# Conditioned transformer block: causal ALiBi attention and top-2 mixture-of-experts feed-forward

A Trainium2 kernel in raw Bass, and a series of changes to it. Each change is traced through the code, then its result is given.

The kernel runs 16 heads as four groups of four; each group walks 36 steps over four 512-token chunks. TensorE makes a first pass of scores into `b1`, whose maxima VectorE reduces, then a second pass into the three-bank ring `b2`, which ScalarE exponentiates into `probs` for the value products in `pv`. The sync engine fills the two `aug` buffers alternately and carries the softmax sums through DRAM for inversion, while Pool scales and adds the group outputs. During and after the last group the tokens are projected, normalised, routed to two of eight experts, scattered to tiles, run through the expert layers and gathered back. Every engine runs its own in-order program, and explicit semaphores order all work between engines.

## The inputs

The reference program's inputs, by name, type and shape:

~~~text
L0_attn_x: float32 [1, 2048, 128]
L0_attn_W_attn: float32 [128, 384]
L0_attn_b_attn: float32 [384]
L0_attn_W_proj: float32 [128, 128]
L0_attn_b_proj: float32 [128]
L0_ffn_router_w: float32 [8, 128]
L0_ffn_w1: float32 [8, 512, 128]
L0_ffn_w2: float32 [8, 128, 512]
L0_ffn_expert_scale: float32 [8]
L0_c: float32 [1, 128]
L0_wmod: float32 [128, 768]
~~~

## The kernel

This version passes the check below. Parts that the changes do not touch are left out, as marked.

~~~python
from contextlib import ExitStack
import numpy as np
import concourse.bass as bass
from concourse import mybir
T, C, H, D = 2048, 128, 16, 8
P = 128
NT = T // P
CW = 512
NC_ = T // CW
TPC = CW // P
HG = 4
G = H // HG
E, F, TOPK = 8, 512, 2
FC = F // P
EPS = 1e-5
BIG = -1e30
PAIRS = HG // 2
HALF = P // 2
PRODUCTS = 6
ALIBI0 = PRODUCTS * D
MAX0 = ALIBI0 + 4
ROWS1, ROWS2 = MAX0, MAX0 + 3
STEPS = [(j, kbs) for j in range(NC_) for kbs in [[kb] for kb in range(TPC * j)] + [[TPC * j], [TPC * j + 1, TPC * j + 3], [TPC * j + 2]]]
NSTEP = len(STEPS)
START = [[s[0] for s in STEPS].index(j) for j in range(NC_)] + [NSTEP]
def task_rows(j, c):
    return [(r,) for r in range(TPC)] if c < j else [(0, 1), (2,), (3,)]
TASKS = [(j, c, rs, b) for j in range(NC_) for c in range(j + 1) for rs in task_rows(j, c) for b in range(PAIRS)]
NTASK = len(TASKS)
TSTART = [[t[0] for t in TASKS].index(j) for j in range(NC_)] + [NTASK]
SETTLE, AHEAD = 4, 6
SETTLE0, AHEAD0 = 2, 8
RING1, RING2 = 4, 3
SLOTS = 2
def width(j, sb):
    return CW - P * max(0, sb - TPC * j)
def value_parts(j, kbs):
    parts, at_ = [], 0
    for kb in kbs:
        w = width(j, kb)
        for c in range(CW - w, CW, P):
            parts.append((kb, at_ + c - (CW - w), c, c + P))
        at_ += w
    halves = []
    for piece in (parts[:len(parts) // 2], parts[len(parts) // 2:]):
        joined = []
        for kb, a, c0, c1 in piece:
            if joined and joined[-1][0] == kb:
                joined[-1] = (kb, joined[-1][1], joined[-1][2], c1)
            else:
                joined.append((kb, a, c0, c1))
        halves.append(joined)
    return halves
VALUE_PARTS = [value_parts(j, kbs) for j, kbs in STEPS]
PASS2 = [HG * sum(width(j, kb) for kb in kbs) for j, kbs in STEPS]
PASSED = [sum(PASS2[:p]) for p in range(NSTEP + 1)]
LEAD = max(TSTART[j + 1] + SETTLE + AHEAD - NTASK * PASSED[START[j]] // PASSED[NSTEP] for j in range(NC_))
# ... lines 58 to 74 left out
PLAN = {first: plan(first) for first in (True, False)}
def turns(p, first, last):
    found = []
    for u in range(2 * NC_ if not last else NC_):
        settled = TSTART[u % NC_ + 1] + NTASK * (u // NC_) + (SETTLE0 if first and u < NC_ else SETTLE)
        if first and u == 0:
            at = -1
        elif settled <= (0 if first else LEAD):
            continue
        else:
            steps = [q for q in range(NSTEP) if PLAN[first][q][-1] >= settled]
            if not steps:
                continue
            at = steps[0]
        if at == p:
            found.append(u)
    return found
SUMS_OUT, SUMS_IN, INVERT, INVERSE_OUT, INVERSE_IN = 3, 4, 8, 9, 10
SCALE_AT = [13, 14, 20, 21]
TABLES_AT, EMPTY_AT, BLANK_AT = 5, [6, 7, 8, 9], 11
BLANKS = 16 * -(-(TOPK * NT + 3 * (E - 1)) // NT)
BIAS_AT = [28, 30, 32, 34]
STACK_AT = {True: [START[1], START[1] + 2, START[1] + 4, START[1] + 6], False: [0, 5, 7, 11]}
LAST_OUT, LAST_IN, LAST_INVERT, LAST_BACK, LAST_INVERSE = [5, 11], [6, 12], [INVERT, 14], [9, 15], [10, 16]
LAST_SCALE = {13: 0, 18: 1}
DEVIATION_AT = {19: 0, 22: 1}
PROJECT = {16: 0, 19: 1, 24: 2}
TURN = {19: 0, 22: 1, 28: 2}
LOGITS = {21: 0, 23: 1, 29: 2}
ROUTE_EXP = {(22, 4): (0, 0), (24, 4): (1, 0), (27, 4): (0, 1), (30, 2): (2, 0), (31, 4): (1, 1), (35, 4): (2, 1)}
COUNT = {25: 0, 33: 1}
PARTS = [(0, TPC), (TPC, 3 * TPC), (3 * TPC, NT)]
NPART = len(PARTS)
PART_OF = [k for k, (n0, n1) in enumerate(PARTS) for n in range(n0, n1)]
NTILES = [TOPK * (n1 - n0) + E - 1 for n0, n1 in PARTS]
MOST = max(NTILES)
BASE = [sum(NTILES[:k]) for k in range(NPART + 1)]
TILES = BASE[NPART]
TILE_PART = [k for k in range(NPART) for _ in range(NTILES[k])]
DEEP = 4
W1_AT = [21, 22, 23, 24, 25, 26, 27, 28]
PAUSE = 512
ROWS_DEEP, OUT_DEEP = 6, 8
STORE_BEHIND = 6
LATE_PROJECT, LATE_RESIDUAL, LATE_TOKENS, LATE_TURN, LATE_LOGITS, LATE_KEEP = 3, 4, 6, 7, 9, 10
LATE_ROUTE = {10: 0, 12: 1, 13: 2, 14: 3, 15: 4, 21: 5}
LATE_EXP = {11: 0, 16: 1}
LATE_COUNT, LATE_PLACE = 16, {17: 0, 18: 1, 19: 2}
JOIN_AT = {27: 0, 28: 1, 29: 2, 30: 3, 44: 4, 46: 5, 48: 6, 50: 7, 52: 8}
STORE_AT = {36: 0}
SEND_BREAK = 8
def take(e, s, n):
    e.wait_ge(s, n)
    e.sem_inc(s, -n)
class Own:
    def __init__(self, e, s):
        self.e, self.s, self.n = e, s, 0
    def inc(self, ins):
        self.n += 1
        ins.then_inc(self.s, 1)
        return self.n
    def wait(self, n=None):
        self.e.wait_ge(self.s, self.n if n is None else n)
    def reset(self):
        self.wait()
        self.e.sem_inc(self.s, -self.n)
        self.n = 0
def build(nc, a):
    fp32, bf16, fp32r = mybir.dt.float32, mybir.dt.bfloat16, mybir.dt.float32r
    ALU, ACT, AX = mybir.AluOpType, mybir.ActivationFunctionType, mybir.AxisListType
    ds = bass.ds
    with ExitStack() as ctx:
        def sb(name, shape, dt=fp32):
            return ctx.enter_context(nc.sbuf_tensor(name, shape, dt))
        def under(name, shape, dt=fp32):
            with nc.sbuf_tensor(name, shape, dt) as t:
                return t
        def sem(name):
            return ctx.enter_context(nc.semaphore(name))
# ... lines 154 to 236 left out
        spot = sb("spot", [P, 2, 2 * TPC, E])
        spot_f = sb("spot_f", [P, 2, 2 * TPC])
        spots = sb("spots", [P, TOPK, NT], mybir.dt.uint32)
        weight = sb("weight", [P, TOPK, NT])
        xt = sb("xt", [P, ROWS_DEEP, C])
        old0, old1 = (x[:, :, :, :].rearrange("p a b t -> p (a b t)").bitcast(fp32) for x in (aug0, aug1))
        w1T = old0[:, 0:E * F]
        w1s = inverse[:, :].rearrange("p (k f) -> p k f", k=DEEP)
        hTt = sb("hTt", [P, 2, P])
        hst = sb("hst", [P, 2, FC, P])
        yt = old1[:, 0:OUT_DEEP * C].rearrange("p (k c) -> p k c", c=C)
        yfin = raw[:, :, :].rearrange("p a t -> p (a t)").rearrange("p (n k c) -> p n k c", k=TOPK, c=C)
        b1 = ctx.enter_context(nc.psum_tensor("b1", [P, RING1, CW], fp32))
        b2 = ctx.enter_context(nc.psum_tensor("b2", [P, RING2, CW], fp32))
        pv = ctx.enter_context(nc.psum_tensor("pv", [P, CW], fp32))
        q_dram = nc.dram_tensor("q_scratch", (P, PRODUCTS, T), bf16, kind="Internal").ap()
        sums_dram = nc.dram_tensor("sums_scratch", (HG, T), fp32, kind="Internal").ap()
        last_sums = nc.dram_tensor("last_sums", (2, HG, CW), fp32, kind="Internal").ap()
        last_back = nc.dram_tensor("last_back", (2, HG, CW), fp32, kind="Internal").ap()
        inverse_dram = nc.dram_tensor("inverse_scratch", (HG, T), fp32, kind="Internal").ap()
        slot_dram = nc.dram_tensor("slot_scratch", (TILES * P, C), fp32, kind="Internal").ap()
        y_dram = nc.dram_tensor("y_scratch", (TILES * P, C), fp32, kind="Internal").ap()
        k_dram = nc.dram_tensor("k_scratch", (P, PRODUCTS, T), bf16, kind="Internal").ap()
# ... lines 260 to 275 left out
        rows_s, rows_in = sem("rows_s"), [sem("rows_in0"), sem("rows_in1")]
        pv_done, yT_s, yn_s = sem("pv_done"), sem("yT_s"), sem("yn_s")
        v_used, v_ready = sem("v_used"), sem("v_ready")
        masks_s = sem("masks_s")
        wp_s = sem("wp_s")
        sums_out, sums_in, invert_s, inverse_out, inverse_in = (sem(n) for n in ("sums_out", "sums_in", "invert_s", "inverse_out", "inverse_in"))
        last_out, last_in, last_s, last_back_out = (sem(n) for n in ("last_out", "last_in", "last_s", "last_back_out"))
        last_inverse_in = [sem("last_inverse_in0"), sem("last_inverse_in1")]
        pj_ps, x2_s = sem("pj_ps"), sem("x2_s")
        lraw_s = sem("lraw_s")
        tables_s, empty_s, blank_out = sem("tables_s"), sem("empty_s"), sem("blank_out")
        both_s, count_ps, place_s, sent_in = sem("both_s"), sem("count_ps"), sem("place_s"), [sem(f"sent_in{k}") for k in range(NPART)]
        xt_in, w1_in = [sem(f"xt_in{k}") for k in range(ROWS_DEEP)], sem("w1_in")
        w1s_s, tT_ps, tT_s, up_ps, silu_s, down_ps, yt_s = (sem(n) for n in ("w1s_s", "tT_ps", "tT_s", "up_ps", "silu_s", "down_ps", "yt_s"))
        y_out = [sem(f"y_out{k}") for k in range(OUT_DEEP)]
        y_in = [sem(f"y_in{n}") for n in range(NT)]
        joined = sem("joined")
        lg_ps, lg_s, pe_s, d_s, ed_s = sem("lg_ps"), sem("lg_s"), sem("pe_s"), sem("d_s"), sem("ed_s")
        stored = sem("stored")
        x_v = a["x"].rearrange("(n p) c -> p n c", p=P)
# ... lines 296 to 299 left out
            for piece in pieces_:
                half = piece // 2
                rows_ = slice(HALF * half, HALF * half + ALIBI0)
                for aug, dram in [((q_aug, q_dram), (k_aug, k_dram))[piece % 2]]:
                    src = dram.rearrange("(g b s d) p t -> g s (d p) b t", b=PAIRS, s=2, d=D)
                    e.dma_start(aug[buf][rows_, :, t0:t1], src[g, half, :, :, t0:t1]).then_inc(done, 16)
        def load_alibi(e, g, buf, done):
            for half in range(2):
                rows_ = slice(HALF * half + ALIBI0, HALF * half + MAX0)
                for k, aug in enumerate((q_aug, k_aug)):
                    src = a["alibi"][k].rearrange("r (g b s) t -> g s r b t", b=PAIRS, s=2)
                    e.dma_start(aug[buf][rows_, :, :], src[g, half]).then_inc(done, 16)
        def send_rows(e, u, buf, halves=(0, 1)):
            t0 = (u % NC_) * CW
            for half in halves:
                for b in range(PAIRS):
                    row, n = HALF * half + MAX0, 3 * (PAIRS * half + b)
                    e.dma_start(q_aug[buf][row:row + 3, b, t0:t0 + CW], rows[n:n + 3, u % 2, :]).then_inc(rows_in[u % 2], 16)
        def unit_y(j):
            return yn[:, j * CW:(j + 1) * CW]
        def raw_y(g, j):
            return raw[:, g % 2, j * CW:(j + 1) * CW]
        def last_part(q):
            return sums[:, T // 32 + q * CW // 32:T // 32 + (q + 1) * CW // 32]
        def tile_outs(j):
            return [(k, 16 * len(range(k, j, OUT_DEEP))) for k in range(OUT_DEEP) if j > k]
        def shared(u, first):
            return first and u < NC_
        @block.sync
        def _(sp):
# ... lines 330 to 338 left out
            def constant_rows(k):
                load_alibi(sp, k, k, const_in[k])
                for half in range(2):
                    sp.dma_start(k_aug[k][HALF * half + MAX0:HALF * half + ROWS2, :, :], a["ones3"][:, 0:PAIRS, :]).then_inc(const_in[k], 16)
            constant_rows(0)
            for c in range(NC_ + 1):
                if c < NC_:
                    sp.wait_ge(piece_s, 2 * (c + 1))
                    t = slice(c * CW, (c + 1) * CW)
                    q_p, k_p = pieces[:, c % 2, 0, :, :], pieces[:, c % 2, 1, :, :]
                    sp.dma_start(q_dram[:, 0:3, t], q_p[:, 0:1, :].to_broadcast([P, 3, CW])).then_inc(piece_out[c], 16)
                    sp.dma_start(q_dram[:, 3:5, t], q_p[:, 1:2, :].to_broadcast([P, 2, CW])).then_inc(piece_out[c], 16)
                    sp.dma_start(q_dram[:, 5:6, t], q_p[:, 2:3, :]).then_inc(piece_out[c], 16)
                    sp.dma_start(k_dram[:, 0:3, t], k_p).then_inc(piece_out[c], 16)
# ... lines 353 to 357 left out
            def group(g, first, last):
                for p in range(-1, NSTEP):
# ... lines 360 to 364 left out
                    if p in STACK_AT[first] and not last:
# ... lines 366 to 368 left out
                        else:
                            sp.wait_ge(exp_done, HG * (NSTEP * g + p))
                        load_stack(sp, g + 1, (g + 1) % 2, 0, NC_, aug_in, [piece])
                        if piece == 3 and not first:
# ... lines 373 to 383 left out
                    if last and p in LAST_OUT:
                        q = LAST_OUT.index(p)
                        sp.wait_ge(yT_s, NC_ * g + q + 1)
                        for h in range(HG):
                            sp.dma_start(last_sums[q, h:h + 1, :], raw[32 * h:32 * h + 1, g % 2, q * CW:(q + 1) * CW]).then_inc(last_out, 16)
                    if last and p in LAST_IN:
                        q = LAST_IN.index(p)
                        sp.wait_ge(last_out, 16 * HG * (q + 1))
                        sp.dma_start(last_part(q), last_sums[q].rearrange("h (p t) -> (h p) t", t=CW // 32)).then_inc(last_in, 16)
                    if g and p == SUMS_IN:
                        sp.wait_ge(sums_out, 16 * HG * g)
# ... lines 395 to 398 left out
                    if last and p in LAST_BACK:
                        q = LAST_BACK.index(p)
                        sp.wait_ge(last_s, q + 1)
                        sp.dma_start(last_back[q].rearrange("h (p t) -> (h p) t", t=CW // 32), last_part(q)).then_inc(last_back_out, 16)
                    if g and p == INVERSE_IN:
                        sp.wait_ge(inverse_out, 16 * g)
                        if g == 1:
                            sp.wait_ge(tables_s, 1)
                        else:
                            sp.wait_ge(yn_s, NC_ * (g - 1))
                        for h in range(HG):
                            row = 32 * h + D * (g - 1)
                            sp.dma_start(inverse[row:row + D, :], inverse_dram[h:h + 1, :].to_broadcast([D, T])).then_inc(inverse_in, 16)
                    if last and p in LAST_INVERSE:
                        q = LAST_INVERSE.index(p)
                        sp.wait_ge(last_back_out, 16 * (q + 1))
                        for h in range(HG):
                            row = 32 * h + D * g
                            sp.dma_start(last_inverse[row:row + D, q * CW:(q + 1) * CW], last_back[q, h:h + 1, :].to_broadcast([D, CW])).then_inc(last_inverse_in[q], 16)
                    for u in turns(p, first, last):
                        take(sp, rows_s, 1)
                        send_rows(sp, u, (g + u // NC_) % 2, (0,) if shared(u, first) else (0, 1))
                    if last and p in W1_AT:
                        n0 = W1_AT.index(p) * E * F // len(W1_AT)
                        n1 = n0 + E * F // len(W1_AT)
                        sp.wait_ge(exp_done, HG * (NSTEP * g + p))
                        sp.dma_start(w1T[:, n0:n1], a["w1T"][:, n0:n1]).then_inc(w1_in, 16)
            group(0, True, False)
            for h in range(HG):
                for g in range(G):
                    row = 32 * h + D * g
                    sp.dma_start(wproj[row:row + D, :], a["wproj"][32 * h:32 * h + D, g, :]).then_inc(proj_in, 16)
            sp.dma_start(bproj[:, :], a["wproj"][D:D + 1, 0, :].to_broadcast([P, C])).then_inc(proj_in, 16)
            group(1, False, False)
            sp.dma_start(w2T[:, :, :], a["w2T"]).then_inc(late_in, 16)
            group(2, False, False)
            group(3, False, True)
            def load_tile(j):
                x, part_ = j % ROWS_DEEP, TILE_PART[j]
                if j == BASE[part_]:
                    sp.wait_ge(sent_in[part_], 16 * TOPK * (PARTS[part_][1] - PARTS[part_][0]))
                if j >= ROWS_DEEP:
                    sp.wait_ge(tT_ps, j - ROWS_DEEP + 1)
                sp.dma_start(xt[:, x, :], slot_dram[j * P:(j + 1) * P, :]).then_inc(xt_in[x], 16)
            def store_tile(j):
                sp.wait_ge(yt_s, j + 1)
                sp.dma_start(y_dram[j * P:(j + 1) * P, :], yt[:, j % OUT_DEEP, :]).then_inc(y_out[j % OUT_DEEP], 16)
            def store_output(n0, n1):
                sp.wait_ge(joined, n1)
                sp.dma_start(o_v[:, n0:n1, :], x_sb[:, n0:n1, :]).then_inc(stored, 16)
            for j in range(TILES):
                load_tile(j)
# ... lines 451 to 457 left out
            for n0, n1 in outputs:
                store_output(n0, n1)
            sp.wait_ge(stored, 16 * (len(STORE_AT) + len(outputs)))
        @block.tensor
        def _(pe):
# ... lines 463 to 469 left out
            def turn_tokens(tokens, c, out, done):
                for i in range(TPC):
                    last = nc.tensor.transpose(out[:, i * P:(i + 1) * P], tokens[:, TPC * c + i, :], ident[:, :])
                last.then_inc(done, 1)
# ... lines 474 to 502 left out
            def banks(c):
                return (b1[:, 3 * (c % 2), :], b1[:, 1, :], b1[:, 2, c * TPC * E:]) if c < NC_ - 1 else (pv[:, :], b2[:, 2, :], pv[:, :])
            def project(c, i):
                if i == 0:
                    pe.wait_ge(y3_s, c + 1)
                    pe.wait_ge(wp_s, 1)
                    if c == 2:
                        pe.wait_ge(x2_s, 1)
                t = (TPC * c + i) * P
                last = mm(banks(c)[0][:, i * C:(i + 1) * C], yn[:, t:t + P], wproj[:, :], start=True, stop=True)
                if i == TPC - 1:
                    last.then_inc(pj_ps, 1)
# ... lines 515 to 519 left out
            def logits(c):
                pe.wait_ge(hT_s, NC_ + c + 1)
                pe.wait_ge(late_in, 5 * 16)
                if 0 < c < NC_ - 1:
                    pe.wait_ge(lraw_s, c)
                for i in range(TPC):
                    t = (TPC * c + i) * P
                    last = mm(banks(c)[2][:, i * E:(i + 1) * E], hT[:, t:t + P], rwT[:, :], start=True, stop=True)
                last.then_inc(lg_ps, 1)
            def count(k):
                pe.wait_ge(both_s, PARTS[k][1] // TPC)
                out = b1[:, 3, :] if k < NPART - 1 else b2[:, 2, :]
                n0, n1 = PARTS[k]
                n_b = n1 - n0
                mm(out[:, 0:n_b * E], lowerb[:, :], both[:, n0:n1, :], start=True, stop=False, skip_group_check=True)
                for i in range(n_b):
                    later = [P, n_b - i, E]
                    last = mm(out[:, (i + 1) * E:(n_b + 1) * E], full[:, :], both[:, n0 + i:n0 + i + 1, :].to_broadcast(later),
                              start=False, stop=(i == n_b - 1), skip_group_check=True)
                last.then_inc(count_ps, 1)
# ... lines 540 to 679 left out
            def turn_tile(j):
                k = j % ROWS_DEEP
                pe.wait_ge(xt_in[k], 16 * (j // ROWS_DEEP + 1))
                if j >= 2:
                    pe.wait_ge(tT_s, j - 1)
                nc.tensor.transpose(b2[:, j % 2, 0:P], xt[:, k, :], ident[:, :]).then_inc(tT_ps, 1)
            def up(j):
                k = j % DEEP
                pe.wait_ge(w1s_s, j + 1)
                pe.wait_ge(tT_s, j + 1)
                if j >= 2:
                    pe.wait_ge(silu_s, j - 1)
                for f in range(FC):
                    last = mm(b1[:, j % 2, f * P:(f + 1) * P], w1s[:, k, f * P:(f + 1) * P], hTt[:, j % 2, :], start=True, stop=True)
                last.then_inc(up_ps, 1)
            def owner_of(j):
                part_ = TILE_PART[j]
                if j == BASE[part_]:
                    pe.wait_ge(place_s, part_ + 1)
                return pe.value_load(expert[0:1, j:j + 1], min_val=0, max_val=E - 1)
            def down(j, e):
                pe.wait_ge(silu_s, j + 1)
                if j == 1:
                    pe.wait_ge(place_s, 2)
                if j >= 2:
                    pe.wait_ge(yt_s, j - 1)
                for f in range(FC):
                    last = mm(b1[:, 2 + j % 2, 0:C], hst[:, j % 2, f, :], w2T[:, ds(e * FC + f, 1), :], start=(f == 0), stop=(f == FC - 1))
                last.then_inc(down_ps, 1)
            pe.wait_ge(hT_s, 2 * NC_ - 1)
            pe.wait_ge(lraw_s, NC_ - 1)
            pe.wait_ge(place_s, 1)
            turn_tile(0)
            for j in range(TILES):
                if j + 1 < TILES:
                    turn_tile(j + 1)
                up(j)
                if j:
                    down(j - 1, owner_)
                owner_ = owner_of(j)
                if j == LATE_PROJECT:
                    for i in range(TPC):
                        project(NC_ - 1, i)
                if j == LATE_TURN:
                    turn_late(NC_ - 1)
                if j == LATE_LOGITS:
                    logits(NC_ - 1)
                if j == LATE_COUNT:
                    count(NPART - 1)
            down(TILES - 1, owner_)
        @block.vector
        def _(dve):
            own = Own(dve, dve_s)
            own.inc(nc.vector.memset(ones[:, :], 1.0))
            def statistics(c, setup=False):
                if setup:
                    dve.wait_ge(x_in[c], 16)
# ... lines 737 to 743 left out
            def scale_tokens(c):
                dve.wait_ge(rstd_s, NC_ + c + 1)
                if c == 0:
                    dve.wait_ge(blank_out, BLANKS)
                for n in range(TPC * c, TPC * (c + 1)):
                    last = nc.vector.tensor_scalar(slots[:, n, :], x_sb[:, n, :], mv[:, n, 0:1], rstd[:, n:n + 1], ALU.subtract, ALU.mult)
                last.then_inc(xn_s, 1)
# ... lines 751 to 755 left out
            own.inc(nc.vector.tensor_scalar(modc[:, 1:4:2], b1[:, 3, 1:4:2], 1.0, None, ALU.add))
            nc.vector.tensor_copy(modc[:, 0:4:2], b1[:, 3, 0:4:2]).then_inc(modc_s, 1)
            dve.wait_ge(w_in, 4 * 16)
            nc.vector.tensor_scalar(bqk[:, 0:1], bqk[:, 0:1], D ** -0.5, None, ALU.mult).then_inc(bqk_s, 1)
            statistics(2, True)
            statistics(3, True)
            def biased_values(c):
                dve.wait_ge(v_ps, c + 1)
                nc.vector.tensor_tensor(v_all[:, TPC * c:TPC * (c + 1), :], b1[:, 2, :].rearrange("p (b c) -> p b c", b=TPC),
                                        bv_bc[:, None, :].to_broadcast([P, TPC, C]), ALU.add).then_inc(v_s, 1)
            def gates():
                dve.wait_ge(gate_ps, 1)
# ... lines 768 to 802 left out
            def add_sums(j):
                mine.wait()
                dve.wait_ge(yn_s, NC_ * (G - 2) + j + 1)
                nc.vector.tensor_tensor(unit_y(j), unit_y(j), raw_y(G - 1, j), ALU.add).then_inc(y3_s, 1)
            mine = Own(dve, dve_g)
            def group(g, first, last):
                n_task, at = 0, 0 if first else LEAD
                for p in range(-1, NSTEP + 1):
                    upto = PLAN[first][p][-1] if 0 <= p < NSTEP else 0
                    if last:
                        upto = min(upto, NTASK)
                    if g and p == INVERT:
                        dve.wait_ge(sums_in, 16 * g)
                        nc.vector.reciprocal(sums[:, 0:T // 32], sums[:, 0:T // 32]).then_inc(invert_s, 1)
                    if last and p in LAST_INVERT:
                        q = LAST_INVERT.index(p)
                        dve.wait_ge(last_in, 16 * (q + 1))
                        nc.vector.reciprocal(last_part(q), last_part(q)).then_inc(last_s, 1)
                    while at < upto:
                        k = at % NTASK
                        j, c, rs, b = TASKS[k]
                        n_task += 1
                        dve.wait_ge(s1_ready, n_task)
                        slot, at_ = 2 * (k % SLOTS), 0
                        for r in rs:
                            w = (r + 1) * P if c == j else CW
                            dst = part[:, j % 2, :, c].rearrange("p (r s b) -> p r s b", s=2, b=PAIRS)[:, r, :, b]
                            ins = nc.vector.tensor_reduce(dst, b1[:, slot:slot + 2, at_:at_ + w], AX.X, ALU.max)
                            at_ += w
                        ins.then_inc(s1_free, 1)
                        at += 1
                        if k + 1 == TSTART[j + 1]:
                            mine.inc(nc.vector.memset(tick[:, 0:1], 0.0))
                            mine.wait()
                            nc.vector.tensor_reduce(nmax[:, j % 2, :, :].rearrange("p r h -> p (r h)"), part[:, j % 2, :, 0:j + 1], AX.X, ALU.max,
                                                    negate=True).then_inc(nmax_s, 1)
                dve.sem_inc(s1_ready, -n_task)
                if not last:
                    mine.reset()
            V = nc.vector
            def step(ins):
                own.inc(ins)
                own.wait()
# ... lines 846 to 857 left out
            def route(k, part):
                NH = TPC
# ... lines 860 to 889 left out
                if part == 5:
# ... lines 891 to 894 left out
                    for b in range(TOPK):
                        step(V.tensor_tensor(lg[:, n, :], hot[:, b, n, :], scale_bc[:, None, :].to_broadcast(wide), ALU.mult))
                        step(V.tensor_reduce(ptop[:, b, n], lg[:, n, :], AX.X, ALU.add))
                        own.inc(V.tensor_tensor(weight[:, b, n], ptop[:, b, n], wtop[:, b, n], ALU.mult))
            def place(k, piece):
                n0, n1 = PARTS[k]
                n_b, n_t = n1 - n0, NTILES[k]
# ... lines 902 to 917 left out
                if piece == 2:
# ... lines 919 to 921 left out
                    step(V.tensor_tensor(spot[:, 0, 0:n_b, :], spot[:, 0, 0:n_b, :], hot[:, 0, n, :], ALU.mult))
                    step(V.tensor_reduce(spot_f[:, :, 0:n_b], spot[:, :, 0:n_b, :], AX.X, ALU.add))
                    V.tensor_copy(spots[:, :, n], spot_f[:, :, 0:n_b]).then_inc(place_s, 1)
            def place_part(k):
                for piece in range(3):
                    place(k, piece)
            dve.wait_ge(mask_in, 6 * 16)
            group(0, True, False)
            dve.wait_ge(late_in, 4 * 16)
            own.inc(V.tensor_scalar(lowerb[:, :], lower[:, :], 0.0, None, ALU.is_lt))
            own.inc(V.tensor_reduce(mine3[:, :], ident[:, :].rearrange("p (h k) -> p h k", k=32)[:, :, 3 * D:4 * D], AX.XY, ALU.add))
            group(1, False, False)
            group(2, False, False)
            group(3, False, True)
            def stage(j):
                part_ = TILE_PART[j]
                if j == BASE[part_]:
                    dve.wait_ge(place_s, part_ + 1)
                    dve.wait_ge(w1_in, 16 * len(W1_AT))
                    dve.wait_ge(yn_s, NC_ * (G - 1))
                e = dve.value_load(expert[0:1, j:j + 1], min_val=0, max_val=E - 1)
                if j >= DEEP:
                    dve.wait_ge(up_ps, j - DEEP + 1)
                V.tensor_copy(w1s[:, j % DEEP, :], w1T[:, ds(e * F, F)]).then_inc(w1s_s, 1)
            def keep(j):
                k = j % OUT_DEEP
                dve.wait_ge(down_ps, j + 1)
                if j >= OUT_DEEP:
                    dve.wait_ge(y_out[k], 16 * (j // OUT_DEEP))
                V.tensor_tensor(yt[:, k, :], b1[:, 2 + j % 2, 0:C], gate[:, 1, :], ALU.mult).then_inc(yt_s, 1)
            def join(n):
                dve.wait_ge(y_in[n], 16 * TOPK)
# ... lines 954 to 1004 left out
        def _(act):
            for dst, src, done in ((ccol[:, :], a["ccol"], c_in), (wmod[:, :], a["wmod"], wmod_in)):
                act.dma_start(dst, src).then_inc(done, 16)
            act.wait_ge(c_in, 16)
            nc.scalar.activation(sil[:, :], ccol[:, :], ACT.Silu).then_inc(silu_c, 1)
            own = Own(act, act_s)
            def features(c, k):
                act.wait_ge(xT_ps, NC_ * k + c + 1)
                turned_ = b2[:, c % 2, :] if k == 0 else b1[:, 1, :] if c < NC_ - 1 else b2[:, 2, :]
                nc.scalar.activation(hT[:, c * CW:(c + 1) * CW], turned_, ACT.Identity,
                                     bias=modc[:, 2 * k:2 * k + 1], scale=modc[:, 2 * k + 1:2 * k + 2]).then_inc(hT_s, 1)
            def scale_tokens(c):
                act.wait_ge(rstd_s, c + 1)
                for n in range(TPC * c, TPC * (c + 1)):
                    last = nc.scalar.activation(xn[:, n, :], x_sb[:, n, :], ACT.Identity, bias=nmr[:, n:n + 1], scale=rstd[:, n:n + 1])
                last.then_inc(xn_s, 1)
# ... lines 1021 to 1025 left out
            for c in range(NC_):
# ... lines 1027 to 1037 left out
                for n in range(2):
                    act.wait_ge(res_s, 2 * c + n + 1)
                    nc.scalar.activation(pieces[:, c % 2, n, 1, :], res[:, n, :], ACT.Copy).then_inc(piece2_s, 1)
                if c + 2 < NC_:
                    scale_tokens(c + 2)
            def route_exp(k, b):
                n = slice(TPC * k, TPC * (k + 1))
                if b == 0:
                    act.wait_ge(lg_s, k + 1)
                    nc.scalar.activation(pr[:, n, :], lg[:, n, :], ACT.Exp).then_inc(pe_s, 1)
                else:
                    act.wait_ge(d_s, k + 1)
                    nc.scalar.activation(wtop[:, 1, n], wtop[:, 0, n], ACT.Exp).then_inc(ed_s, 1)
            def copy_values(g, j):
                act.wait_ge(pv_done, NSTEP * g + START[j + 1])
                nc.scalar.activation(raw_y(g, j), pv[:, :], ACT.Copy).then_inc(yT_s, 1)
            def group(g, first, last, n2):
                def turned(u, n2):
                    act.wait_ge(s2_ready, n2)
                    copy = nc.scalar.activation(rows[:, u % 2, :], b2[0:3 * HG, (n2 - 1) % RING2, 0:CW // 2].bitcast(bf16), ACT.Copy)
                    if shared(u, first):
                        own.inc(copy)
                        own.wait()
                        act.sem_inc(rows_s, 1)
                        send_rows(act, u, 0, (1,))
                    else:
                        copy.then_inc(rows_s, 1)
                for u in turns(-1, first, last):
                    n2 += 1
                    turned(u, n2)
                for p in range(NSTEP + 1):
                    if p < NSTEP:
                        w = PASS2[p] // HG
                        if NSTEP * g + p >= 2:
                            act.wait_ge(pv_done, NSTEP * g + p - 1)
                        for hh in range(HG):
                            if p in START and (p or g) and hh == HG // 2:
                                copy_values(*((g, START.index(p) - 1) if p else (g - 1, NC_ - 1)))
                            if last and (p, hh) in ROUTE_EXP:
                                route_exp(*ROUTE_EXP[p, hh])
                            n2 += 1
                            act.wait_ge(s2_ready, n2)
                            nc.scalar.activation(probs[:, p % 2, hh, 0:w], b2[:, (n2 - 1) % RING2, 0:w], ACT.Exp).then_inc(exp_done, 1)
                        for u in turns(p, first, last):
                            n2 += 1
                            turned(u, n2)
                    if last and p in TURN:
                        features(TURN[p], 1)
                    if last and (p, HG) in ROUTE_EXP:
                        route_exp(*ROUTE_EXP[p, HG])
                if last:
                    copy_values(g, NC_ - 1)
                return n2
            n2 = group(0, True, False, 0)
            n2 = group(1, False, False, n2)
            n2 = group(2, False, False, n2)
            group(3, False, True, n2)
            def tile_features(j):
                act.wait_ge(tT_ps, j + 1)
                if j >= 2:
                    act.wait_ge(up_ps, j - 1)
                nc.scalar.activation(hTt[:, j % 2, :], b2[:, j % 2, 0:P], ACT.Identity, bias=modc[:, 2:3], scale=modc[:, 3:4]).then_inc(tT_s, 1)
            def silu(j):
                act.wait_ge(up_ps, j + 1)
                if j >= 2:
                    act.wait_ge(down_ps, j - 1)
                nc.scalar.activation(hst[:, j % 2, :, :].rearrange("p f t -> p (f t)"), b1[:, j % 2, :], ACT.Silu).then_inc(silu_s, 1)
            tile_features(0)
            for j in range(TILES):
                if j + 1 < TILES:
                    tile_features(j + 1)
                silu(j)
                if j == LATE_TURN:
                    features(NC_ - 1, 1)
                if j in LATE_EXP:
                    route_exp(NC_ - 1, LATE_EXP[j])
        @block.gpsimd
        def _(pool):
            own = Own(pool, pool_s)
            norms = [0]
            def deviation(c, setup=False):
                norms[0] += 1
                pool.wait_ge(var_s, norms[0])
                n = slice(TPC * c, TPC * (c + 1))
                own.inc(nc.gpsimd.tensor_scalar(rstd[:, n], mv[:, n, 1], EPS, None, ALU.add))
                own.wait()
                if setup:
                    own.inc(nc.gpsimd.tensor_tensor(rstd[:, n], rstd[:, n], neg_half[:, 0:TPC], ALU.pow))
                    own.wait()
                    own.inc(nc.gpsimd.tensor_tensor(nmr[:, n], rstd[:, n], mv[:, n, 0], ALU.mult))
                    own.wait()
                    nc.gpsimd.tensor_scalar(nmr[:, n], nmr[:, n], -1.0, None, ALU.mult).then_inc(rstd_s, 1)
                else:
                    nc.gpsimd.tensor_tensor(rstd[:, n], rstd[:, n], neg_half[:, 0:TPC], ALU.pow).then_inc(rstd_s, 1)
            own.inc(nc.gpsimd.memset(neg_half[:, :], -0.5))
            deviation(0, True)
            deviation(1, True)
            pool.wait_ge(w_in, 4 * 16)
            own.inc(nc.gpsimd.tensor_copy(identb[:, :], ident[:, :]))
            own.wait()
            pool.wait_ge(mask_in, 6 * 16)
            nc.gpsimd.tensor_copy(identh[:, :, :], diag32[:, 0, :, :]).then_inc(masks_s, 1)
            nc.gpsimd.tensor_copy(maskQ[:, :, :], diag32[:, 1, :, :]).then_inc(masks_s, 1)
# ... lines 1141 to 1144 left out
            own.inc(nc.gpsimd.memset(v_cur[:, :, :, 3 * D:4 * D], 1.0))
            pool.wait_ge(v_s, NC_)
            own.wait()
            def values(q, g):
# ... lines 1149 to 1166 left out
            def project_weights():
                pool.wait_ge(proj_in, 16 * (HG * G + 1))
                pool.wait_ge(gate_s, 1)
                nc.gpsimd.tensor_tensor(wproj[:, :], wproj[:, :], gate[:, 0, :], ALU.mult).then_inc(wp_s, 1)
                own.inc(nc.gpsimd.tensor_tensor(bproj[:, :], bproj[:, :], gate[:, 0, :], ALU.mult))
                own.wait()
            def add_bias(c):
                xc = x_sb[:, TPC * c:TPC * (c + 1), :]
                nc.gpsimd.tensor_tensor(xc, xc, bproj[:, None, :].to_broadcast([P, TPC, C]), ALU.add).then_inc(bias_s, 1)
            mine = Own(pool, pool_g)
            def cut_maxima(u):
# ... lines 1178 to 1186 left out
            def scale_values(g, j):
                y, scaled = unit_y(j), raw_y(g, j)
                if g == 0:
                    nc.gpsimd.tensor_tensor(y, scaled, inverse[:, j * CW:(j + 1) * CW], ALU.mult).then_inc(yn_s, 1)
                    return
                own.inc(nc.gpsimd.tensor_tensor(scaled, scaled, inverse[:, j * CW:(j + 1) * CW], ALU.mult))
                own.wait()
                nc.gpsimd.tensor_tensor(y, y, scaled, ALU.add).then_inc(yn_s, 1)
            def scale_last(q):
                pool.wait_ge(last_inverse_in[q], 16 * HG)
                pool.wait_ge(yT_s, NC_ * (G - 1) + q + 1)
                y, scaled = unit_y(q), raw_y(G - 1, q)
                own.inc(nc.gpsimd.tensor_tensor(scaled, scaled, last_inverse[:, q * CW:(q + 1) * CW], ALU.mult))
                own.wait()
                nc.gpsimd.tensor_tensor(y, y, scaled, ALU.add).then_inc(y3_s, 1)
            def space_out():
                own.inc(nc.gpsimd.memset(pause[:, :], 0.0))
                own.wait()
# ... lines 1205 to 1208 left out
            def send_part(k):
                n0, n1 = PARTS[k]
                pool.wait_ge(xn_s, NC_ + n1 // TPC)
                pool.wait_ge(blank_out, BLANKS)
                pool.wait_ge(place_s, k + 1)
                for n in range(n0, n1):
                    if k == 1 and n == n0 + SEND_BREAK // TOPK:
                        deviation(NC_ - 1)
                    send(k, n)
            def gather_part(k):
                for m, n_out in tile_outs(BASE[k + 1]):
                    pool.wait_ge(y_out[m], n_out)
                for n in range(*PARTS[k]):
                    for b in range(TOPK):
                        if k < NPART - 1:
                            space_out()
                        nc.gpsimd.indirect_dma_start(yfin[:, n, b, :], None, y_dram[0:BASE[k + 1] * P, :], bass.IndirectOffsetOnAxis(ap=spots[:, b, n:n + 1], axis=0)).then_inc(y_in[n], 16)
            def group(g, first, last):
                for p in range(-1, NSTEP + 1):
                    for u in turns(p, first, last):
                        cut_maxima(u)
                    if p == 4:
                        take(pool, v_used, 1)
                        values(3, g)
                    if g == 1:
                        if p == TABLES_AT:
                            tables()
                        if p in EMPTY_AT:
                            n = slice(TPC * EMPTY_AT.index(p), TPC * (EMPTY_AT.index(p) + 1))
                            own.inc(nc.gpsimd.memset(slots[:, n, :], 0.0))
                        if p == EMPTY_AT[-1]:
                            own.wait()
                            nc.gpsimd.memset(tick[:, 7:8], 0.0).then_inc(empty_s, 1)
                        if p == BIAS_AT[0] - 1:
                            project_weights()
                        if p in BIAS_AT:
                            add_bias(BIAS_AT.index(p))
                    for j in range(NC_ if g else 0):
                        if p == SCALE_AT[j]:
                            if j == 0:
                                pool.wait_ge(inverse_in, 16 * HG * g)
                            scale_values(g - 1, j)
                    if last and p in DEVIATION_AT:
                        deviation(DEVIATION_AT[p])
                    if last and p in LAST_SCALE:
                        scale_last(LAST_SCALE[p])
                    for q in range(3):
                        if p == START[3] + TPC * (q + 1) + 1 and not last:
                            take(pool, v_used, 1)
                            values(q, g + 1)
                mine.reset()
            group(0, True, False)
            group(1, False, False)
            group(2, False, False)
            group(G - 1, False, True)
            deviation(2)
            send_part(0)
            send_part(1)
            gather_part(0)
            send_part(2)
            gather_part(1)
            gather_part(2)
def kernel(L0_attn_x, L0_attn_W_attn, L0_attn_b_attn, L0_attn_W_proj, L0_attn_b_proj, L0_ffn_router_w, L0_ffn_w1, L0_ffn_w2,
# ... lines 1272 to 1309 left out
    aps = {n: nc.dram_tensor(f"in_{n}", v.shape, mybir.dt.from_np(v.dtype), kind="ExternalInput").ap() for n, v in arrays.items()}
    aps["out"] = nc.dram_tensor("out_0", (T, C), mybir.dt.float32, kind="ExternalOutput").ap()
# ... lines 1312 to 1315 left out
~~~

## The check

Each version is built for the chip and then run in the instruction-level simulator with its race detector on. The run must end, and the outputs must be finite and agree with the reference within bounds. A version can fail by a data race (a PSUM bank conflict among them), a semaphore race, a deadlock, NaN or inf, wrong values, a read of memory that it has not written, or a refusal by the build. The simulator fills memory that was never written with NaN and refuses most reads of bytes that still belong to an earlier tile.

## Change 1, to the kernel above

~~~diff
--- before.py
+++ after.py
@@ -89,7 +89,7 @@
         if at == p:
             found.append(u)
     return found
-SUMS_OUT, SUMS_IN, INVERT, INVERSE_OUT, INVERSE_IN = 3, 4, 8, 9, 10
+SUMS_OUT, SUMS_IN, INVERT, INVERSE_OUT, INVERSE_IN = 4, 6, 7, 9, 11
 SCALE_AT = [13, 14, 20, 21]
 TABLES_AT, EMPTY_AT, BLANK_AT = 5, [6, 7, 8, 9], 11
 BLANKS = 16 * -(-(TOPK * NT + 3 * (E - 1)) // NT)
~~~

This change moves the step numbers at which the softmax sums go out to DRAM, return, are inverted, and come back as `inverse`. Two things are to be checked: whether the `sums_in` and `last_in` waits that the Vector engine now reaches at step 7 can be met without later work of its own, and whether the `inverse` rows loaded at step 11 land before `scale_values` reads them.

Vector takes its `INVERT` block at step 7, before that step's reductions; until then its `group` waits only on `s1_ready` and on itself. The sync engine sends the sums out at step 4 and passes `p == SUMS_IN` at 6. In the last group `LAST_OUT[0]` is 5 and `LAST_IN[0]` is 6.

ScalarE supplies both: `copy_values(g - 1, NC_ - 1)` at step 0, and `copy_values(3, 0)` at `START[1]` = 3, which brings `yT_s` to the 13 that step 5 wants. For groups 1 and 2 the stack load at step 5 waits for exponentials of steps 0 to 4, chunks 0 and 1. Their `settled` values, 10 and 24, lie under `LEAD` = 41, so their maxima predate the group. Nothing after Vector's step 7 is needed.

At step 11 four loads add 16 each to `inverse_in`. Pool's `pool.wait_ge(inverse_in, 16 * HG * g)` at step 13 precedes all four `scale_values`. The next group's loads first wait for `yn_s` of `NC_ * (g - 1)`, results Pool makes behind that wait, so its count holds only loads already due.

Verdict: it passes the check.

Result: the version passed the check.

## Change 2, to the kernel above

~~~diff
--- before.py
+++ after.py
@@ -925,7 +925,6 @@
             def place_part(k):
                 for piece in range(3):
                     place(k, piece)
-            dve.wait_ge(mask_in, 6 * 16)
             group(0, True, False)
             dve.wait_ge(late_in, 4 * 16)
             own.inc(V.tensor_scalar(lowerb[:, :], lower[:, :], 0.0, None, ALU.is_lt))
@@ -1010,7 +1009,7 @@
             own = Own(act, act_s)
             def features(c, k):
                 act.wait_ge(xT_ps, NC_ * k + c + 1)
-                turned_ = b2[:, c % 2, :] if k == 0 else b1[:, 1, :] if c < NC_ - 1 else b2[:, 2, :]
+                turned_ = b2[:, 2, :] if k == 0 else b1[:, 1, :] if c < NC_ - 1 else b2[:, 2, :]
                 nc.scalar.activation(hT[:, c * CW:(c + 1) * CW], turned_, ACT.Identity,
                                      bias=modc[:, 2 * k:2 * k + 1], scale=modc[:, 2 * k + 1:2 * k + 2]).then_inc(hT_s, 1)
             def scale_tokens(c):
~~~

This change removes the Vector engine's `mask_in` wait before its first group and makes `features` read `b2[:, 2, :]` whenever `k == 0`. Two things are to be checked: whether every Vector read of data loaded under `mask_in` is ordered after that load by another wait, and whether the bank `features` reads holds the transposes that its `xT_ps` wait announces.

With `g == 0` Vector's `group` reads `b1` behind `s1_ready` and `part` behind `mine.wait()`. The two instructions after it read `lower`, behind `dve.wait_ge(late_in, 4 * 16)`, and `ident`, which Pool copies behind `w_in`, a count Vector has passed too. The mask tile `diag32` is read by Pool behind its own `mask_in` wait. The deleted wait guards none of these reads.

`logits` waits for `hT_s` of `NC_ + c + 1`, so the first four `hT_s` increments belong to `features(c, 0)`. The transposes that `xT_ps` announces lie where the kernel above reads them, in `b2[:, c % 2, :]`, and the diff leaves their writer alone. `xT_ps` of 1 therefore says that bank 0 is filled. The reader now opens bank 2.

The score ring reaches bank 2 at `n2` = 3, where `(n2 - 1) % RING2` is 2. That is inside `group(0)`, whose scores need the `hT` still being made. At `features(0, 0)` bank 2 is unwritten, and ScalarE reads it. The Trainium skill, "PSUM — Partial Sum Buffer", says PSUM keeps what an earlier kernel left, so a chip would compute from that.

Verdict: it reads memory that it has not written, or goes out of bounds.

Result: the version read memory that it had not written, or went out of bounds.

~~~text
RuntimeError: Attempt to read data for psum tensor b2 (id: 2) accessed memory that's uninitialized
~~~

## Change 3, on top of change 1

~~~diff
--- before.py
+++ after.py
@@ -240,8 +240,8 @@
         weight = sb("weight", [P, TOPK, NT])
         xt = sb("xt", [P, ROWS_DEEP, C])
         old0, old1 = (x[:, :, :, :].rearrange("p a b t -> p (a b t)").bitcast(fp32) for x in (aug0, aug1))
-        w1T = old0[:, 0:E * F]
-        w1s = inverse[:, :].rearrange("p (k f) -> p k f", k=DEEP)
+        w1s = old0[:, 0:DEEP * F].rearrange("p (k f) -> p k f", k=DEEP)
+        w2s = old0[:, DEEP * F:2 * DEEP * F].rearrange("p (k f c) -> p k f c", k=DEEP, f=FC)
         hTt = sb("hTt", [P, 2, P])
         hst = sb("hst", [P, 2, FC, P])
         yt = old1[:, 0:OUT_DEEP * C].rearrange("p (k c) -> p k c", c=C)
@@ -285,8 +285,8 @@
         lraw_s = sem("lraw_s")
         tables_s, empty_s, blank_out = sem("tables_s"), sem("empty_s"), sem("blank_out")
         both_s, count_ps, place_s, sent_in = sem("both_s"), sem("count_ps"), sem("place_s"), [sem(f"sent_in{k}") for k in range(NPART)]
-        xt_in, w1_in = [sem(f"xt_in{k}") for k in range(ROWS_DEEP)], sem("w1_in")
-        w1s_s, tT_ps, tT_s, up_ps, silu_s, down_ps, yt_s = (sem(n) for n in ("w1s_s", "tT_ps", "tT_s", "up_ps", "silu_s", "down_ps", "yt_s"))
+        xt_in, w1s_in = [sem(f"xt_in{k}") for k in range(ROWS_DEEP)], [sem(f"w1s_in{k}") for k in range(DEEP)]
+        w2s_s, tT_ps, tT_s, up_ps, silu_s, down_ps, yt_s = (sem(n) for n in ("w2s_s", "tT_ps", "tT_s", "up_ps", "silu_s", "down_ps", "yt_s"))
         y_out = [sem(f"y_out{k}") for k in range(OUT_DEEP)]
         y_in = [sem(f"y_in{n}") for n in range(NT)]
         joined = sem("joined")
@@ -418,11 +418,6 @@
                     for u in turns(p, first, last):
                         take(sp, rows_s, 1)
                         send_rows(sp, u, (g + u // NC_) % 2, (0,) if shared(u, first) else (0, 1))
-                    if last and p in W1_AT:
-                        n0 = W1_AT.index(p) * E * F // len(W1_AT)
-                        n1 = n0 + E * F // len(W1_AT)
-                        sp.wait_ge(exp_done, HG * (NSTEP * g + p))
-                        sp.dma_start(w1T[:, n0:n1], a["w1T"][:, n0:n1]).then_inc(w1_in, 16)
             group(0, True, False)
             for h in range(HG):
                 for g in range(G):
@@ -434,7 +429,13 @@
             group(2, False, False)
             group(3, False, True)
             def load_tile(j):
-                x, part_ = j % ROWS_DEEP, TILE_PART[j]
+                k, x, part_ = j % DEEP, j % ROWS_DEEP, TILE_PART[j]
+                if j == BASE[part_]:
+                    sp.wait_ge(place_s, part_ + 1)
+                e = sp.value_load(expert[0:1, j:j + 1], min_val=0, max_val=E - 1)
+                if j >= DEEP:
+                    sp.wait_ge(up_ps, j - DEEP + 1)
+                sp.dma_start(w1s[:, k, :], a["w1T"][:, ds(e * F, F)]).then_inc(w1s_in[k], 16)
                 if j == BASE[part_]:
                     sp.wait_ge(sent_in[part_], 16 * TOPK * (PARTS[part_][1] - PARTS[part_][0]))
                 if j >= ROWS_DEEP:
@@ -685,26 +686,23 @@
                 nc.tensor.transpose(b2[:, j % 2, 0:P], xt[:, k, :], ident[:, :]).then_inc(tT_ps, 1)
             def up(j):
                 k = j % DEEP
-                pe.wait_ge(w1s_s, j + 1)
+                pe.wait_ge(w1s_in[k], 16 * (j // DEEP + 1))
                 pe.wait_ge(tT_s, j + 1)
                 if j >= 2:
                     pe.wait_ge(silu_s, j - 1)
                 for f in range(FC):
                     last = mm(b1[:, j % 2, f * P:(f + 1) * P], w1s[:, k, f * P:(f + 1) * P], hTt[:, j % 2, :], start=True, stop=True)
                 last.then_inc(up_ps, 1)
-            def owner_of(j):
-                part_ = TILE_PART[j]
-                if j == BASE[part_]:
-                    pe.wait_ge(place_s, part_ + 1)
-                return pe.value_load(expert[0:1, j:j + 1], min_val=0, max_val=E - 1)
-            def down(j, e):
+            def down(j):
+                k = j % DEEP
+                pe.wait_ge(w2s_s, j + 1)
                 pe.wait_ge(silu_s, j + 1)
                 if j == 1:
                     pe.wait_ge(place_s, 2)
                 if j >= 2:
                     pe.wait_ge(yt_s, j - 1)
                 for f in range(FC):
-                    last = mm(b1[:, 2 + j % 2, 0:C], hst[:, j % 2, f, :], w2T[:, ds(e * FC + f, 1), :], start=(f == 0), stop=(f == FC - 1))
+                    last = mm(b1[:, 2 + j % 2, 0:C], hst[:, j % 2, f, :], w2s[:, k, f, :], start=(f == 0), stop=(f == FC - 1))
                 last.then_inc(down_ps, 1)
             pe.wait_ge(hT_s, 2 * NC_ - 1)
             pe.wait_ge(lraw_s, NC_ - 1)
@@ -715,8 +713,7 @@
                     turn_tile(j + 1)
                 up(j)
                 if j:
-                    down(j - 1, owner_)
-                owner_ = owner_of(j)
+                    down(j - 1)
                 if j == LATE_PROJECT:
                     for i in range(TPC):
                         project(NC_ - 1, i)
@@ -726,7 +723,7 @@
                     logits(NC_ - 1)
                 if j == LATE_COUNT:
                     count(NPART - 1)
-            down(TILES - 1, owner_)
+            down(TILES - 1)
         @block.vector
         def _(dve):
             own = Own(dve, dve_s)
@@ -937,12 +934,11 @@
                 part_ = TILE_PART[j]
                 if j == BASE[part_]:
                     dve.wait_ge(place_s, part_ + 1)
-                    dve.wait_ge(w1_in, 16 * len(W1_AT))
-                    dve.wait_ge(yn_s, NC_ * (G - 1))
+                    dve.wait_ge(late_in, 5 * 16)
                 e = dve.value_load(expert[0:1, j:j + 1], min_val=0, max_val=E - 1)
                 if j >= DEEP:
-                    dve.wait_ge(up_ps, j - DEEP + 1)
-                V.tensor_copy(w1s[:, j % DEEP, :], w1T[:, ds(e * F, F)]).then_inc(w1s_s, 1)
+                    dve.wait_ge(down_ps, j - DEEP + 1)
+                V.tensor_copy(w2s[:, j % DEEP, :, :], w2T[:, ds(e * FC, FC), :]).then_inc(w2s_s, 1)
             def keep(j):
                 k = j % OUT_DEEP
                 dve.wait_ge(down_ps, j + 1)
@@ -1248,8 +1244,6 @@
                             if j == 0:
                                 pool.wait_ge(inverse_in, 16 * HG * g)
                             scale_values(g - 1, j)
-                    if last and p in DEVIATION_AT:
-                        deviation(DEVIATION_AT[p])
                     if last and p in LAST_SCALE:
                         scale_last(LAST_SCALE[p])
                     for q in range(3):
@@ -1261,6 +1255,8 @@
             group(1, False, False)
             group(2, False, False)
             group(G - 1, False, True)
+            deviation(0)
+            deviation(1)
             deviation(2)
             send_part(0)
             send_part(1)
~~~

This change streams each tile's expert weights into `w1s` by DMA and `w2s` by Vector copy, both placed in `old0`, and moves `deviation(0)` and `deviation(1)` after the Pool engine's last group. Two things are to be checked: whether every reader of `aug0` has finished before those writes, and whether Pool can finish that group without work that waits on the moved `rstd_s` increments.

`old0` is the bytes of `aug0`, the buffer of groups 0 and 2 under `(g + 1) % 2`. The first `w1s` load stands in `load_tile(0)`, behind the sync engine's `group(3, False, True)`, whose step 5 waits for `yT_s` of 13. The thirteenth increment is `copy_values(3, 0)`, which ScalarE reaches only after the `s2_ready` wait of every exponential in group 2. The score matmuls that read the buffer are then complete. Vector's `w2s` copies stand behind its own last group, where `last_in` at step 7 carries the same order. `w1s` and `w2s` take separate 2048-word halves, reused after `up_ps` and `down_ps` of `j - DEEP + 1`.

Setup raises `rstd_s` four times. A fifth is wanted by Vector's `scale_tokens`, and Vector's `group` holds no such call, so it delivers every `nmax_s` without one. Pool's `scale_last` at 13 and 18 waits on `last_inverse_in`, loaded at sync steps 10 and 16, and on `yT_s` from ScalarE steps 3 and 10. `scale_values` at 20 and 21 waits on no other engine. Pool leaves the group and runs `deviation(0)`, `(1)` and `(2)` in count order.

Verdict: it passes the check.

Result: the version passed the check.
